# A change to a kernel

A Trainium2 kernel in raw Bass. Each change is traced through the code before it is run; then its result is given, and at the end why.

## The inputs

From the reference program:

~~~python
kernel_name = 'mk_prb_d1_jaxref_r4_b363d1'
_drawn_inputs = setup_inputs
def setup_inputs(seed: int=0):
    np.random.seed(seed)
    _w = jnp.asarray
    def _L0_attn_setup():
        import jax, jax.numpy as jnp
        import numpy as np
        BSZ, L, D, N = (2, 512, 256, 16)
        key = jax.random.key(seed)
        ks = jax.random.split(key, 6)
        x = jax.random.normal(ks[0], (BSZ, L, D), dtype=jnp.float32)
        A = -0.5 - 0.5 * jax.random.uniform(ks[1], (D, N), dtype=jnp.float32)
        s = 1.0 / np.sqrt(D)
        W_delta = jax.random.normal(ks[2], (D, D), dtype=jnp.float32) * s
        delta_bias = jnp.zeros((D,), dtype=jnp.float32)
        W_B = jax.random.normal(ks[3], (D * N, D), dtype=jnp.float32) * s
        W_C = jax.random.normal(ks[4], (D * N, D), dtype=jnp.float32) * s
        return {'x': x, 'A': A, 'W_delta': W_delta, 'delta_bias': delta_bias, 'W_B': W_B, 'W_C': W_C}
    _L0_attn_in = _L0_attn_setup()
    def _L0_ffn_setup():
        import jax, jax.numpy as jnp
        import numpy as np
        E = 8
        K = 2
        D = 256
        P = 1024
        key = jax.random.key(seed)
        ks = jax.random.split(key, 8)
        s = lambda fan_in: 1.0 / np.sqrt(fan_in)
        x = jax.random.normal(ks[0], (2, 512, D), dtype=jnp.float32)
        W1 = jax.random.normal(ks[1], (E, D, P), dtype=jnp.float32) * s(D)
        b1 = jax.random.normal(ks[2], (E, P), dtype=jnp.float32) * 0.01
        W2 = jax.random.normal(ks[3], (E, P, D), dtype=jnp.float32) * s(P)
        b2 = jax.random.normal(ks[4], (E, D), dtype=jnp.float32) * 0.01
        Wr = jax.random.normal(ks[5], (D, E), dtype=jnp.float32) * s(D)
        br = jax.random.normal(ks[6], (E,), dtype=jnp.float32) * 0.01
        return {'x': x, 'W1': W1, 'b1': b1, 'W2': W2, 'b2': b2, 'Wr': Wr, 'br': br}
    _L0_ffn_in = _L0_ffn_setup()
    _d = {'L0_attn_x': _L0_attn_in['x'], 'L0_attn_A': _L0_attn_in['A'], 'L0_attn_W_delta': _L0_attn_in['W_delta'], 'L0_attn_delta_bias': _L0_attn_in['delta_bias'], 'L0_attn_W_B': _L0_attn_in['W_B'], 'L0_attn_W_C': _L0_attn_in['W_C'], 'L0_ffn_W1': _L0_ffn_in['W1'], 'L0_ffn_b1': _L0_ffn_in['b1'], 'L0_ffn_W2': _L0_ffn_in['W2'], 'L0_ffn_b2': _L0_ffn_in['b2'], 'L0_ffn_Wr': _L0_ffn_in['Wr'], 'L0_ffn_br': _L0_ffn_in['br']}
    _x0 = _d['L0_attn_x']
    _d['L0_attn_x'] = jax.random.normal(jax.random.fold_in(jax.random.key(seed), 1), (2, 2048, 256), dtype=_x0.dtype)
    del _x0
    return _d
def setup_inputs(seed=0):
    import zlib
    import numpy as np
    out = dict(_drawn_inputs(seed))
    spreads = {'L0_attn_delta_bias': (0.0, 0.1)}
    factors = {'L0_ffn_b1': 38.052, 'L0_ffn_b2': 25.632, 'L0_ffn_br': 5.714}
    for name, (base, spread) in spreads.items():
        noise = np.random.default_rng([zlib.crc32(name.encode()), seed]).standard_normal(out[name].shape)
        drawn = base * np.exp(spread * noise) if base else spread * noise
        out[name] = jnp.asarray(drawn.astype(out[name].dtype))
    for name, factor in factors.items():
        out[name] = (out[name] * factor).astype(out[name].dtype)
    return out
~~~

## The kernel

This version passes the check below. Parts that the changes do not touch are left out, as marked.

~~~python
from contextlib import ExitStack
import concourse.bass as bass
import concourse.mybir as mybir
from concourse.alu_op_type import AluOpType as ALU
F32 = mybir.dt.float32
F16 = mybir.dt.float16
I32 = mybir.dt.int32
U32 = mybir.dt.uint32
ACT = mybir.ActivationFunctionType
AX = mybir.AxisListType
P = 128
B, L, D = 2, 2048, 256
T = B * L
N = 16
E = 8
F = 1024
KC = D // P
FC = F // P
NT = T // P
CH = 512
CT = CH // P
NCH = T // CH
RCH = L // CH
EPS = 1e-5
WSCALE = 64.0
BT = 256
BS = BT // P
NBLK = 2 * T // BT + E - 1
NSLOT = NBLK * BT
MAXB = T // BT
BIG = 3.0e38
TILES = KC * N
PIECE = 1024
NPIECE = 4
class Chain:
    def __init__(self, eng, sem):
        self.eng, self.sem, self.n = eng, sem, 0
# ... lines 38 to 51 left out
def softplus_parts(nc, act, keep, src, z_ready, z_count, chain, chain_at, taken, ln_done):
# ... lines 53 to 59 left out
    act.wait_ge(chain, chain_at + KC)
    nc.scalar.activation(keep["zt"][:], keep["zt"][:], ACT.Exp, scale=-1.0).then_inc(chain, 1)
    act.wait_ge(chain, chain_at + (KC + 1))
    nc.scalar.activation(keep["zt"][:], keep["zt"][:], ACT.Ln, bias=1.0).then_inc(ln_done, 1)
def prologue(nc, io, keep, banks, ctx):
    def sb(name, shape, dt):
        return ctx.enter_context(nc.sbuf_tensor(name, shape, dt))
    def sem(name):
        return ctx.enter_context(nc.semaphore(name))
    GN = 2
    GW = GN * D
    NG = N // GN
    stB, stC = (keep["yall"][:, m:m + 2].rearrange("p a b c -> p (a b c)").rearrange(
        "p (r c m) -> p r c m", r=2, c=KC) for m in (0, 2))
    xall = keep["xall"]
    xcur = sb("xcur", [P, 2, CT, D], F32)
# ... lines 76 to 86 left out
    ones = sb("ones", [P, P], F16)
    tri = sb("tri", [P, P], F16)
    rev = sb("rev", [P, E], F32)
    thr = sb("thr", [P, MAXB], F32)
    blk = sb("blk", [P, NBLK], F32)
    one_r = sb("one_r", [P, NT * E], F32)
    zero = keep["yall"][:, NCH - 1, 0, 0:D]
    rel, zt, dcur = keep["rel"], keep["zt"], keep["dcur"]
    small_in = sem("small_in")
    wgrp_in = [sem("wgrp_in0"), sem("wgrp_in1")]
    x_in = [sem("x_in0"), sem("x_in1")]
    consts = sem("consts")
    zero_set = sem("zero_set")
    b_hi = sem("b_hi")
    b_lo = sem("b_lo")
    c_hi = sem("c_hi")
    c_lo = sem("c_lo")
    wd_hi = sem("wd_hi")
    wd_lo = sem("wd_lo")
    stat_chain = sem("stat_chain")
    act_chain = sem("act_chain")
    var_ready = sem("var_ready")
    std_ready = sem("std_ready")
    xn_ready = sem("xn_ready")
    xn_kept = sem("xn_kept")
    xt_ready = sem("xt_ready")
    xt_hi = sem("xt_hi")
    xt_lo = sem("xt_lo")
    gap_ready = sem("gap_ready")
    gap_exp = sem("gap_exp")
    cnt_ready = sem("cnt_ready")
    cnt_sum = sem("cnt_sum")
    sc_ready = sem("sc_ready")
    z_ready = sem("z_ready")
    z_chain = sem("z_chain")
    ln_ready = sem("ln_ready")
    delta_ready = sem("delta_ready")
    wb_v = io["WBT"].rearrange("(c p) m -> p c m", p=P)
    wc_v = io["WCT"].rearrange("(c p) m -> p c m", p=P)
    x_v = io["x"].rearrange("b (i p) d -> p b i d", p=P)
    WB = keep["WB"][:].rearrange("p h c n d -> p h c (n d)")
    WC = keep["WC"][:].rearrange("p h c n d -> p h c (n d)")
    xT = keep["xT"]
    def router_sb(name):
        return sb(name, [P, NT, E], F32)
    sc, oh1, oh2, tmp = router_sb("sc"), router_sb("oh1"), router_sb("oh2"), router_sb("tmp")
    mx = sb("mx", [P, 2, NT], F32)
    top = sb("top", [P, NT], F32)
    M = sb("M", [P, E, NT], F32)
    cs = sb("cs", [P, E, NT], F32)
    rowc = sb("rowc", [P, E], F16)
    before = sb("before", [P, E], F32)
# ... lines 139 to 144 left out
    ebf = sb("ebf", [P, NBLK], F32)
    def xt_at(part, kc, i, par, lo=0, n=CH):
        return xT[:, bass.ds(i * 2 + par, 1), part, kc, lo:lo + n].squeeze(1)
    block = ctx.enter_context(nc.Block())
    @block.sync
    def _(sp):
        for b in range(B):
            sp.dma_start(xall[:, b * NT // B:(b + 1) * NT // B, :], x_v[:, b, :, :]).then_inc(x_in[b], 16)
        sp.dma_start(stWd[:], io["WdT"].rearrange("(c p) m -> p c m", p=P)).then_inc(small_in, 16)
        sp.dma_start(stWr[:], io["Wr"].rearrange("(c p) m -> p c m", p=P)).then_inc(small_in, 16)
        sp.dma_start(brb[:], io["br"].partition_broadcast(P)).then_inc(small_in, 16)
        sp.dma_start(keep["A"][:], io["A"].rearrange("(h p) n -> p h n", p=P)).then_inc(small_in, 16)
        sp.dma_start(keep["dbias"][:], io["dbias"]).then_inc(small_in, 16)
        with sp.Fori(0, NG // 2) as i:
            for par in range(2):
                sp.wait_ge(b_lo, i * 2 + (par + 1))
                sp.wait_ge(c_lo, i * 2 + (par + 1))
                at = i * (2 * GW) + par * GW
                sp.dma_start(stB[:, par], wb_v[:, :, bass.ds(at, GW)]).then_inc(wgrp_in[par], 16)
                sp.dma_start(stC[:, par], wc_v[:, :, bass.ds(at, GW)]).then_inc(wgrp_in[par], 16)
        sp.wait_ge(zero_set, 1)
        sp.dma_start(io["xs"].rearrange("(p r) d -> p r d", p=P),
                     zero.unsqueeze(1).broadcast_to([P, NSLOT // P, D])).then_inc(keep["zeros_out"], 16)
    @block.gpsimd
    def _(pool):
        pool.sem_inc(c_lo, 2)
        pool.sem_inc(xn_kept, 2)
        nc.gpsimd.memset(zero, 0.0).then_inc(zero_set, 1)
        nc.gpsimd.memset(ident[:], 0.0)
        nc.gpsimd.memset(tri[:], 1.0)
        nc.gpsimd.memset(ones[:], 1.0)
        nc.gpsimd.memset(one_r[:], 1.0).then_inc(consts, 1)
        pool.wait_ge(consts, 1)
        nc.gpsimd.affine_select(out=ident[:], in_=ident[:], compare_op=ALU.not_equal, fill=1.0, base=0,
                                pattern=[[-1, P]], channel_multiplier=1)
        nc.gpsimd.affine_select(out=tri[:], in_=tri[:], compare_op=ALU.is_gt, fill=0.0, base=0,
                                pattern=[[1, P]], channel_multiplier=-1)
        nc.gpsimd.iota(rev[:], pattern=[[-1, E]], base=E, channel_multiplier=0,
                       allow_small_or_imprecise_dtypes=True)
        nc.gpsimd.iota(thr[:], pattern=[[BT, MAXB]], base=0, channel_multiplier=0,
                       allow_small_or_imprecise_dtypes=True)
        nc.gpsimd.iota(blk[:], pattern=[[1, NBLK]], base=0, channel_multiplier=0,
                       allow_small_or_imprecise_dtypes=True).then_inc(consts, 1)
        with pool.Fori(0, NG // 2) as i:
            for par in range(2):
                pool.wait_ge(xn_ready, i * 2 + (par + 1))
                nc.gpsimd.tensor_copy(xall[:, bass.ds(i * (2 * CT) + par * CT, CT), :], xcur[:, par]).then_inc(xn_kept, 1)
                pool.wait_ge(c_hi, i * 2 + (par + 1))
                at = i * (2 * GW) + par * GW
                nc.gpsimd.tensor_tensor(WC[:, 1, :, bass.ds(at, GW)], stC[:, par], WC[:, 0, :, bass.ds(at, GW)],
                                        ALU.subtract).then_inc(c_lo, 1)
        pool.wait_ge(ln_ready, 1)
        nc.gpsimd.tensor_tensor(dcur[:, 0], rel[:, 0], zt[:, 0], ALU.add).then_inc(delta_ready, 1)
        pool.wait_ge(delta_ready, 1)
    @block.scalar
    def _(act):
        act.wait_ge(small_in, 80)
        nc.scalar.activation(stWd[:], stWd[:], ACT.Copy, scale=WSCALE).then_inc(act_chain, 1)
        nc.scalar.activation(stWr[:], stWr[:], ACT.Copy, scale=WSCALE).then_inc(act_chain, 1)
        act.wait_ge(act_chain, 2)
        nc.scalar.activation(Wd[:, 0], stWd[:], ACT.Copy).then_inc(wd_hi, 1)
        nc.scalar.activation(Wr[:, 0], stWr[:], ACT.Copy).then_inc(wd_hi, 1)
        act.wait_ge(var_ready, 1)
        nc.scalar.activation(va[:], vb[:], ACT.Sqrt).then_inc(std_ready, 1)
        def weight_group(i, par):
            at = i * (2 * GW) + par * GW
            act.wait_ge(wgrp_in[par], i * 32 + 32)
            nc.scalar.activation(stC[:, par], stC[:, par], ACT.Copy, scale=WSCALE).then_inc(act_chain, 1)
            nc.scalar.activation(WB[:, 0, :, bass.ds(at, GW)], stB[:, par], ACT.Copy, scale=WSCALE).then_inc(b_hi, 1)
            act.wait_ge(act_chain, i * 2 + (par + 3))
            nc.scalar.activation(WC[:, 0, :, bass.ds(at, GW)], stC[:, par], ACT.Copy).then_inc(c_hi, 1)
        with act.Fori(0, NCH // 2) as i:
            for par in range(2):
                weight_group(i, par)
                for kc in range(KC):
                    act.wait_ge(xt_ready, i * (2 * KC) + ((par + 2) * KC + kc + 1))
                    nc.scalar.activation(xt_at(0, kc, i, par), banks[par * KC + kc][:], ACT.Copy).then_inc(xt_hi, 1)
        softplus_parts(nc, act, keep, banks[4:6], z_ready, 1, z_chain, 0, None, ln_ready)
        act.wait_ge(gap_ready, 1)
        nc.scalar.activation(keep["w"][:, 1, :], keep["w"][:, 0, :], ACT.Exp).then_inc(gap_exp, 1)
    @block.vector
    def _(dve):
        v = nc.vector
        dve.sem_inc(b_lo, 2)
        dve.sem_inc(xt_lo, 2 * KC)
        for b in range(B):
            dve.wait_ge(x_in[b], 16)
            with dve.Fori(b * (NT // B // 4), (b + 1) * (NT // B // 4)) as i:
                for q in range(4):
                    one = bass.ds(i * 4 + q, 1)
                    v.bn_stats(stats[:, one, :].rearrange("p a b -> p (a b)"),
                               xall[:, one, :].rearrange("p a b -> p (a b)")).then_inc(stat_chain, 1)
        ch = Chain(dve, stat_chain)
        ch.n = NT
# ... lines 239 to 258 left out
        with dve.Fori(0, NCH // 2) as i:
            for par in range(2):
                dve.wait_ge(xn_kept, i * 2 + (par + 1))
                dve.wait_ge(xt_ready, i * (2 * KC) + KC * (par + 1))
                for q in range(CT):
                    t = i * (2 * CT) + (par * CT + q)
                    ins = v.tensor_scalar(xcur[:, par, q, :], xall[:, bass.ds(t, 1), :].rearrange("p a b -> p (a b)"),
                                          mean[:, bass.ds(t, 1)], rstd[:, bass.ds(t, 1)],
                                          ALU.subtract, ALU.mult)
                ins.then_inc(xn_ready, 1)
            for par in range(2):
                at = i * (2 * GW) + par * GW
                dve.wait_ge(b_hi, i * 2 + (par + 1))
                v.scalar_tensor_tensor(WB[:, 1, :, bass.ds(at, GW)], stB[:, par], WSCALE, WB[:, 0, :, bass.ds(at, GW)],
                                       ALU.mult, ALU.subtract).then_inc(b_lo, 1)
                for kc in range(KC):
                    dve.wait_ge(xt_hi, i * (2 * KC) + (par * KC + kc + 1))
# ... lines 276 to 298 left out
        last = cs[:, :, NT - 1]
# ... lines 300 to 321 left out
        ch.run(v.tensor_scalar(keep["eblk"][:], ebf[:], float(E - 1), None, ALU.min))
# ... lines 323 to 327 left out
    def _(pe):
        mm = nc.tensor.matmul
        pe.sem_inc(xt_ready, 2 * KC)
        pe.wait_ge(consts, 2)
        pe.wait_ge(wd_lo, 2)
        with pe.Fori(0, NCH // 2) as i:
            for par in range(2):
                pe.wait_ge(xn_ready, i * 2 + par + 1)
                pe.wait_ge(xt_lo, i * (2 * KC) + KC * (par + 1))
                for kc in range(KC):
                    for q in range(CT):
                        ins = nc.tensor.transpose(banks[par * KC + kc][:, q * P:(q + 1) * P],
                                                  xcur[:, par, q, kc * P:(kc + 1) * P], ident[:])
                    ins.then_inc(xt_ready, 1)
            for par in range(2):
                at = i * (2 * CH) + par * CH
                pe.wait_ge(xt_lo, i * (2 * KC) + (par + 3) * KC)
                for q in range(CT):
                    n = 0
                    for kc in range(KC):
                        for a, b in ((0, 0), (0, 1), (1, 0), (1, 1)):
                            n += 1
                            ins = mm(banks[6][:, bass.ds(i * (2 * CT * E) + (par * CT + q) * E, E)],
                                     xt_at(a, kc, i, par, q * P, P), Wr[:, b, kc, :],
                                     start=(n == 1), stop=(n == 4 * KC))
                ins.then_inc(sc_ready, 1)
        project_z(nc, keep, banks[4:6], 0, z_ready)
        pe.wait_ge(cnt_ready, 1)
        mm(banks[7][:, 0:E], tri[:], rowc[:], start=True, stop=True)
        mm(banks[7][:, E:2 * E], ones[:], rowc[:], start=True, stop=True).then_inc(cnt_sum, 1)
def scan_phase(nc, io, keep, banks, ctx, row):
    split_weights, combine = row == 0, row == 1
    def sb(name, shape, dt):
        return ctx.enter_context(nc.sbuf_tensor(f"{name}_{row}", shape, dt))
    def sem(name):
        return ctx.enter_context(nc.semaphore(f"{name}_{row}"))
    AR = 4
# ... lines 365 to 372 left out
    xT, WB, WC, A = keep["xT"], keep["WB"], keep["WC"], keep["A"]
# ... lines 374 to 389 left out
    U_CR, UX_CR, H_CR, HC_CR, ACC_CR, ST_CR, D_CR = 2, 1, AR, 2, 1, AR, 1
    ACCS = TILES - KC
    Z_AT, Z_LOG, D_NEXT, D_HERE = 3, 6, 20, 2
# ... lines 393 to 401 left out
    if combine:
# ... lines 403 to 405 left out
        xres = sb("xres", [P, 2, CT, D], F32)
        ob = sb("ob", [P, 2, CT, D], F32)
        sidx = sb("sidx", [P, 2, 2, CT], U32)
        ycur_done = sem("ycur_done")
        idx_done = sem("idx_done")
        turned = sem("turned")
        gathered = [sem("gathered0"), sem("gathered1")]
        xres_in = [sem("xres_in0"), sem("xres_in1")]
        o_ready = sem("o_ready")
        o_step = sem("o_step")
        o_used = sem("o_used")
        out_sent = [sem("out_sent0"), sem("out_sent1")]
    STEPS = 2 * CT
    def tile(s):
        return s // N, s % N
    def chunk(t, c):
        return t[:, bass.ds(c + row * RCH, 1)].squeeze(1)
    def group_chunk(c, g, last):
        return NCH - 1 if last and g == 0 else c + 3 * g
    def group_at(c, g, last):
        return c * 2 + (1 - g if last else g)
    def group_tiles(c, g, last):
        return bass.ds(group_chunk(c, g, last) * CT, CT)
    def chunks(eng, body):
        if combine:
            with eng.Fori(0, RCH - 1) as c:
                body(c, False)
            body(RCH - 1, True)
        else:
            with eng.Fori(0, RCH) as c:
                body(c, False)
    PIECES = E * NPIECE // RCH
    EPC = E // RCH
    STRIDE = TILES // PIECES
    def store_piece(sp, c, k):
        ex = c * EPC + k // NPIECE
        sp.wait_ge(p_lo, c * PIECES + (k + 1 + 2))
        sp.dma_start(io["wsplit"][bass.ds(ex, 1), :, k % NPIECE, :, :].rearrange("a p h f -> p (a h) f"),
                     whl[:, k % 2]).then_inc(piece_out[k % 2], 16)
    block = ctx.enter_context(nc.Block())
    @block.sync
    def _(sp):
        if split_weights:
            with sp.Fori(0, RCH) as c:
                for k in range(PIECES):
                    par = k % 2
                    ex = c * EPC + k // NPIECE
                    pc = k % NPIECE
                    sp.wait_ge(p_lo, c * PIECES + (k + 1))
                    if pc < KC:
                        src = io["W1"][bass.ds(ex, 1), pc * P:(pc + 1) * P, :].rearrange("a p f -> p (a f)")
                        sp.dma_start(wst[:, par, :], src).then_inc(piece_in[par], 16)
                    else:
                        fc = (pc - KC) * (FC // 2)
                        src = io["W2"][bass.ds(ex, 1), fc * P:(fc + FC // 2) * P, :]\
                            .rearrange("a (c p) d -> p (a c) d", p=P)
                        sp.dma_start(wst[:, par, :].rearrange("p (c d) -> p c d", d=D), src).then_inc(piece_in[par], 16)
                    if k >= 1:
                        store_piece(sp, c, k - 1)
                store_piece(sp, c, PIECES - 1)
            for par in range(2):
                sp.wait_ge(piece_out[par], (RCH * PIECES // 2 + 1) * 16)
        def body(c, last):
            order = (1, 0) if last else (0, 1)
            for g in order:
                sp.wait_ge(o_used, c * 2 + (g + 1))
                sp.dma_start(xres[:, g], io["x_tok"][:, group_tiles(c, g, last), :]).then_inc(xres_in[g], 16)
            for g in order:
                sp.wait_ge(o_ready, group_at(c, g, last) + 1)
                sp.dma_start(io["out_tok"][:, group_tiles(c, g, last), :], ob[:, g]).then_inc(out_sent[g], 16)
        if combine:
            chunks(sp, body)
            for g in range(2):
                sp.wait_ge(out_sent[g], (RCH + 1) * 16)
    @block.scalar
    def _(act):
        act.sem_inc(state_saved, ST_CR)
        if split_weights:
            act.wait_ge(keep["zeros_out"], 16)
        act.sem_inc(z_taken, KC)
        def save_state(c, s):
            act.wait_ge(h_done, c * TILES + (s + 1 + H_CR))
            nc.scalar.activation(state[:, s:s + 1], hb[:, s % AR, CH - 1:CH], ACT.Copy).then_inc(state_saved, 1)
        def body(c, last):
            for s in range(TILES):
                hf, n = tile(s)
                if n == 0:
                    act.wait_ge(delta_done, c * 2 + (hf + 1))
                act.wait_ge(h_done, c * TILES + (s + 1))
                nc.scalar.activation(aexp[:, s % AR], dcur[:, hf, :], ACT.Exp,
                                     scale=A[:, hf, n:n + 1]).then_inc(a_ready, 1)
                if s >= 3:
                    save_state(c, s - 3)
                if s == Z_LOG and not last:
                    act.wait_ge(delta_done, c * 2 + 2)
                    softplus_parts(nc, act, keep, Ops, z_ready, c + 1, z_chain, c * (KC + 1), z_taken, ln_done)
                if split_weights and s % STRIDE == 1:
                    k = s // STRIDE
                    par = k % 2
                    act.wait_ge(piece_in[par], (c * (PIECES // 2) + (k // 2 + 1)) * 16)
                    nc.scalar.activation(wst[:, par, :], wst[:, par, :], ACT.Copy, scale=WSCALE).then_inc(p_scaled, 1)
                    act.wait_ge(piece_out[par], (c * (PIECES // 2) + (k // 2 + 1)) * 16)
                    act.wait_ge(p_scaled, c * PIECES + (k + 1))
                    nc.scalar.activation(whl[:, par, 0, :], wst[:, par, :], ACT.Copy).then_inc(p_hi, 1)
                if combine and s in (5, 19) and not (last and s == 5):
                    take_y(c, s // 19, last)
            for s in range(TILES - 3, TILES):
                save_state(c, s)
            if last:
                take_y(c, 0, last)
        def take_y(c, g, last):
            act.wait_ge(acc_done, (c + (1 if last and g == 0 else 0)) * ACCS + 1)
            act.wait_ge(turned, group_at(c, g, last) + 1)
            nc.scalar.activation(ycur[:, g], yall[:, bass.ds(group_chunk(c, g, last), 1)].squeeze(1), ACT.Copy,
                                 scale=1.0 / (WSCALE * WSCALE)).then_inc(ycur_done, 1)
        chunks(act, body)
    @block.gpsimd
    def _(pool):
        pool.sem_inc(ux_done, UX_CR)
        pool.sem_inc(delta_done, D_CR)
        if split_weights:
            pool.sem_inc(p_lo, 2)
            pool.sem_inc(piece_out[0], 16)
            pool.sem_inc(piece_out[1], 16)
            pool.wait_ge(keep["zeros_out"], 16)
        if combine:
            pool.sem_inc(out_sent[0], 16)
            pool.sem_inc(out_sent[1], 16)
        def body(c, last, scatter=()):
            pool.wait_ge(ux_done, c * TILES + 1)
            nc.gpsimd.tensor_tensor(x32[:], chunk(xT, c)[:, 0], chunk(xT, c)[:, 1], ALU.add).then_inc(x32_done, 1)
            pool.wait_ge(x32_done, c + 1)
            if combine:
                pool.wait_ge(o_used, c * 2 + 2)
                for g in range(2):
                    ins = nc.gpsimd.tensor_copy(sidx[:, g], keep["slot"][:, :, group_tiles(c, g, last)])
                ins.then_inc(idx_done, 1)
                pool.wait_ge(idx_done, c + 1)
            for s in range(TILES):
                hf, n = tile(s)
                pool.wait_ge(u_done, c * TILES + (s + 1 + U_CR))
                pool.wait_ge(h_done, c * TILES + (s + AR - 1))
                nc.gpsimd.tensor_tensor(uxb[:, s % 2], ub[:, s % 2], x32[:, hf], ALU.mult).then_inc(ux_done, 1)
                if s == D_HERE:
                    pool.wait_ge(a_ready, c * TILES + 1)
                    nc.gpsimd.tensor_tensor(dcur[:, 1], rel[:, 1], zt[:, 1], ALU.add).then_inc(delta_done, 1)
                if s == D_NEXT and not last:
                    pool.wait_ge(a_ready, c * TILES + N)
                    pool.wait_ge(ln_done, c + 1)
                    nc.gpsimd.tensor_tensor(dcur[:, 0], rel[:, 0], zt[:, 0], ALU.add).then_inc(delta_done, 1)
                if split_weights and s % STRIDE == 3:
                    k = s // STRIDE
                    par = k % 2
                    pool.wait_ge(p_hi, c * PIECES + (k + 1))
                    nc.gpsimd.tensor_tensor(whl[:, par, 1, :], wst[:, par, :], whl[:, par, 0, :],
                                            ALU.subtract).then_inc(p_lo, 1)
                for i, k in scatter[s:s + 1]:
                    nc.gpsimd.indirect_dma_start(
                        out=io["xs"], out_offset=bass.IndirectOffsetOnAxis(keep["slot"][:, k, i:i + 1], 0),
                        in_=keep["xall"][:, i, :], in_offset=None).then_inc(keep["scattered"], 16)
                if combine and s < 4 * CT:
                    g, q, k = s // (2 * CT), s % (2 * CT) // 2, s % 2
                    nc.gpsimd.indirect_dma_start(
                        out=gat[:, g, q, k, :], out_offset=None, in_=io["ys"],
                        in_offset=bass.IndirectOffsetOnAxis(sidx[:, g, k, q:q + 1], 0)).then_inc(gathered[g], 16)
        if split_weights:
            todo = [(i, k) for i in range(NT) for k in range(2)]
            straight = len(todo) // TILES
            for c in range(straight):
                body(c, False, todo[c * TILES:(c + 1) * TILES])
            with pool.Fori(straight, RCH) as c:
                body(c, False)
            pool.wait_ge(keep["scattered"], len(todo) * 16)
        else:
            chunks(pool, body)
    @block.vector
    def _(dve):
        v = nc.vector
        dve.sem_inc(u_done, U_CR)
        dve.sem_inc(h_done, H_CR)
        dve.sem_inc(hc_done, HC_CR)
        dve.sem_inc(acc_done, ACC_CR)
        if combine:
            dve.sem_inc(o_used, 2)
            dve.sem_inc(o_step, STEPS)
        v.memset(state[:], 0.0)
        def u_op(c, s):
            dve.wait_ge(a_ready, c * TILES + (s + 1))
            dve.wait_ge(B_ready, c * TILES + (s + 1))
            v.scalar_tensor_tensor(ub[:, s % 2], aexp[:, s % AR], -1.0, Bps[s % 2][:], ALU.add,
                                   ALU.mult).then_inc(u_done, 1)
        def scan_op(c, s):
            dve.wait_ge(ux_done, c * TILES + (s + 1 + UX_CR))
            dve.wait_ge(state_saved, c * TILES + (s + 1))
            v.tensor_tensor_scan(hb[:, s % AR], aexp[:, s % AR], uxb[:, s % 2], state[:, s:s + 1],
                                 ALU.mult, ALU.add).then_inc(h_done, 1)
        def hc_op(c, s):
            hf, n = tile(s)
            dve.wait_ge(C_ready, c * TILES + (s + 1))
            dve.wait_ge(h_done, c * TILES + (s + 1 + H_CR))
            dst = Yps[hf][:] if n == 0 else hcb[:, s % 2]
            v.scalar_tensor_tensor(dst, hb[:, s % AR], keep["rA"][:, hf, n:n + 1], Cps[s % 2][:], ALU.mult,
                                   ALU.mult).then_inc(hc_done, 1)
        def acc_op(c, s):
            hf, n = tile(s)
            if n == 0:
                return
            dve.wait_ge(hc_done, c * TILES + (s + 1 + HC_CR))
            dve.wait_ge(acc_done, c * ACCS + (hf * (N - 1) + n - 1 + ACC_CR))
            dst = chunk(yall, c)[:, hf] if n == N - 1 else Yps[hf][:]
            v.tensor_tensor(dst, Yps[hf][:], hcb[:, s % 2], ALU.add).then_inc(acc_done, 1)
        def out_op(c, g, k, last):
            q = k % CT
            at = group_at(c, g, last)
            tok = bass.ds(group_chunk(c, g, last) * CT + q, 1)
            if k < CT:
                if k == 0:
                    dve.wait_ge(gathered[g], c * (2 * CT * 16) + 2 * CT * 16)
                    dve.wait_ge(out_sent[g], c * 16 + 16)
                    dve.wait_ge(turned, at + 3)
                v.scalar_tensor_tensor(ob[:, g, q], gat[:, g, q, 0], keep["w"][:, 0, tok],
                                       Ops[q // 2][:, q % 2 * D:(q % 2 + 1) * D], ALU.mult, ALU.add).then_inc(o_step, 1)
            elif k < STEPS:
                dve.wait_ge(o_step, at * STEPS + (q + 1 + STEPS))
                v.scalar_tensor_tensor(ob[:, g, q], gat[:, g, q, 1], keep["w"][:, 1, tok], ob[:, g, q],
                                       ALU.mult, ALU.add).then_inc(o_step, 1)
            else:
                dve.wait_ge(xres_in[g], c * 16 + 16)
                dve.wait_ge(o_step, at * STEPS + 2 * STEPS)
                v.tensor_tensor(ob[:, g], ob[:, g], xres[:, g], ALU.add).then_inc(o_ready, 1)
                dve.wait_ge(o_ready, at + 1)
                dve.sem_inc(o_used, 1)
        def body(c, last):
            for s in range(TILES):
                u_op(c, s)
                if s >= 1:
                    scan_op(c, s - 1)
                if s >= 2:
                    acc_op(c, s - 2)
                if s >= 1:
                    hc_op(c, s - 1)
                if combine and not last and 10 <= s <= 10 + STEPS:
                    out_op(c, 0, s - 10, last)
                if combine and s >= 23:
                    out_op(c, 1, s - 23, last)
            scan_op(c, TILES - 1)
            acc_op(c, TILES - 2)
            hc_op(c, TILES - 1)
            acc_op(c, TILES - 1)
            if last:
                for k in range(STEPS + 1):
                    out_op(c, 0, k, last)
        chunks(dve, body)
    @block.tensor
    def _(pe):
        mm = nc.tensor.matmul
        if combine:
            pe.sem_inc(turned, 2)
        def project(bank, W, c, s, done):
            hf, n = tile(s)
            k = 0
            for kc in range(KC):
                for a, b in ((0, 0), (0, 1), (1, 0)):
                    k += 1
                    ins = mm(bank[:], W[:, a, kc, n, hf * P:(hf + 1) * P], chunk(xT, c)[:, b, kc, :],
                             start=(k == 1), stop=(k == 3 * KC))
            ins.then_inc(done, 1)
        def project_c(c, s):
            pe.wait_ge(hc_done, c * TILES + (s + 1))
            project(Cps[s % 2], WC, c, s, C_ready)
        def turn(c, g, last):
            pe.wait_ge(ycur_done, group_at(c, g, last) + 1)
            pe.wait_ge(o_step, group_at(c, g, last) * STEPS + CT)
            pe.wait_ge(z_taken, (c + (0 if last else 1)) * KC + KC)
            for q in range(CT):
                for hf in range(KC):
# ... lines 682 to 685 left out
        def body(c, last):
            for s in range(TILES):
                pe.wait_ge(u_done, c * TILES + (s + 1))
                project(Bps[s % 2], WB, c, s, B_ready)
                if s >= 1:
                    project_c(c, s - 1)
                if s == Z_AT and not last:
                    if combine:
                        pe.wait_ge(o_step, c * (2 * STEPS) + CT)
                    pe.wait_ge(z_taken, c * KC + KC)
                    project_z(nc, keep, Ops, c + (row * RCH + 1), z_ready)
                if combine and s == 8 and not last:
                    turn(c, 0, last)
                if combine and s == 21:
                    turn(c, 1, last)
            project_c(c, TILES - 1)
            if last:
                turn(c, 0, last)
        chunks(pe, body)
def expert_phase(nc, io, keep, banks, ctx):
    def sb(name, shape, dt):
        return ctx.enter_context(nc.sbuf_tensor(name, shape, dt))
    def sem(name):
        return ctx.enter_context(nc.semaphore(name))
# ... lines 710 to 720 left out
    w1_in = [sem("w1_in0"), sem("w1_in1")]
# ... lines 722 to 733 left out
    PAIRS = FC // 2
    xs_v = io["xs"].rearrange("(b s p) d -> p b s d", s=BS, p=P)
    ys_v = io["ys"].rearrange("(b s p) d -> p b s d", s=BS, p=P)
    block = ctx.enter_context(nc.Block())
    @block.sync
    def _(sp):
        def load(b, par):
            ex = sp.value_load(keep["eblk"][0:1, bass.ds(b, 1)], min_val=0, max_val=E - 1)
            sp.wait_ge(T_done, b + 1)
            sp.dma_start(xb[:, par], xs_v[:, bass.ds(b, 1)].rearrange("p b s d -> p (b s) d")).then_inc(xb_in[par], 16)
            sp.wait_ge(H_done, b * PAIRS + PAIRS)
            sp.wait_ge(gelu_done, b * FC + FC)
            sp.dma_start(w1[:, par], io["wsplit"][bass.ds(ex, 1), :, 0:KC].rearrange("a p c h f -> p (a c) h f"))\
                .then_inc(w1_in[par], 16)
            sp.dma_start(b1[:, par], io["b1"][bass.ds(ex, 1)].rearrange("a p c -> p (a c)")).then_inc(w1_in[par], 16)
        def store(b, par):
            sp.wait_ge(y_taken, b + (1 + 2))
            sp.dma_start(ys_v[:, bass.ds(b, 1)].rearrange("p b s d -> p (b s) d"), yo[:, par]).then_inc(y_out[par], 16)
        sp.sem_inc(y_out[0], 16)
        sp.sem_inc(y_out[1], 16)
        sp.wait_ge(keep["scattered"], 2 * NT * 16)
        load(0, 0)
        load(1, 1)
        with sp.Fori(0, NBLK // 2 - 1) as i:
            for par in range(2):
                load(i * 2 + (2 + par), par)
                store(i * 2 + par, par)
        load(NBLK - 1, 0)
        store(NBLK - 3, 0)
        store(NBLK - 2, 1)
        store(NBLK - 1, 0)
        sp.wait_ge(y_out[0], (NBLK // 2 + 2) * 16)
        sp.wait_ge(y_out[1], (NBLK // 2 + 1) * 16)
    @block.gpsimd
    def _(pool):
        def load(b, par):
            ex = pool.value_load(keep["eblk"][0:1, bass.ds(b, 1)], min_val=0, max_val=E - 1)
            pool.wait_ge(y_taken, b + 1)
            pool.dma_start(w2[:, par].rearrange("p c h f d -> p c h (f d)"),
                           io["wsplit"][bass.ds(ex, 1), :, KC:NPIECE].rearrange("a p c h f -> p (a c) h f"))\
                .then_inc(w2_in[par], 16)
            pool.dma_start(b2[:, par], io["b2"][bass.ds(ex, 1), :].broadcast_to([P, D])).then_inc(w2_in[par], 16)
        with pool.Fori(0, NBLK // 2) as i:
            for par in range(2):
                load(i * 2 + par, par)
        load(NBLK - 1, 0)
    @block.tensor
    def _(pe):
        mm = nc.tensor.matmul
# ... lines 783 to 793 left out
        def hidden(b, par, half):
            pe.wait_ge(xlo_done, b + 1 + 2)
            pe.wait_ge(w1_in[par], half * 32 + 32)
            for fc in range(FC):
                if fc % 2 == 0:
# ... lines 799 to 837 left out
    def _(act):
        act.sem_inc(gelu_done, 2 * FC)
        def x_high(b, par):
            act.wait_ge(T_done, b + 1 + 2)
            act.wait_ge(H_done, b * PAIRS + PAIRS)
            nc.scalar.activation(xbt[:, par, 0].rearrange("p c s -> p (c s)"), Tps[par][:], ACT.Copy).then_inc(xhi_done, 1)
        def gelus(b, par, half):
            act.wait_ge(w1_in[par], half * 32 + 32)
            for fc in range(FC):
                if fc % 2 == 0:
                    act.wait_ge(H_done, b * PAIRS + (fc // 2 + 1 + 2 * PAIRS))
                if fc % (FC // 2) == 0:
                    act.wait_ge(hlo_done, b * 2 + (fc // (FC // 2) + 1 + 2))
                nc.scalar.activation(h32[:, fc, :], Hps[fc // 2][:, fc % 2 * BT:(fc % 2 + 1) * BT],
                                     ACT.Gelu_apprx_tanh, bias=b1[:, par, fc:fc + 1],
                                     scale=1.0 / WSCALE).then_inc(gelu_done, 1)
        x_high(0, 0)
        with act.Fori(0, NBLK // 2) as i:
            gelus(i * 2, 0, i)
            x_high(i * 2 + 1, 1)
            gelus(i * 2 + 1, 1, i)
            x_high(i * 2 + 2, 0)
        gelus(NBLK - 1, 0, NBLK // 2)
    @block.vector
    def _(dve):
        v = nc.vector
        dve.sem_inc(xlo_done, 2)
        dve.sem_inc(hlo_done, 4)
        dve.sem_inc(y_taken, 2)
        def x_low(b, par):
            dve.wait_ge(xhi_done, b + 1)
            v.tensor_tensor(xbt[:, par, 1].rearrange("p c s -> p (c s)"), Tps[par][:],
                            xbt[:, par, 0].rearrange("p c s -> p (c s)"), ALU.subtract).then_inc(xlo_done, 1)
        def split_h(b, par):
            dve.wait_ge(Y_done, b + 1)
            for q in range(2):
                fs = slice(q * (FC // 2), (q + 1) * (FC // 2))
                dve.wait_ge(gelu_done, b * FC + ((q + 1) * (FC // 2) + 2 * FC))
                v.tensor_copy(hs[:, par, 0, fs, :], h32[:, fs, :]).then_inc(hhi_done, 1)
                dve.wait_ge(hhi_done, b * 2 + (q + 1))
                v.tensor_tensor(hs[:, par, 1, fs, :], h32[:, fs, :], hs[:, par, 0, fs, :],
                                ALU.subtract).then_inc(hlo_done, 1)
        def take_y(b, par, half):
            dve.wait_ge(Y_done, b + 1 + 2)
            dve.wait_ge(y_out[par], half * 16 + 16)
            v.scalar_tensor_tensor(yo[:, par], Yps[par][:].rearrange("p (s d) -> p s d", d=D), 1.0 / WSCALE,
                                   b2[:, par].unsqueeze(1).broadcast_to([P, BS, D]), ALU.mult,
                                   ALU.add).then_inc(y_taken, 1)
        x_low(0, 0)
        split_h(0, 0)
        x_low(1, 1)
        with dve.Fori(0, NBLK // 2 - 1) as i:
            split_h(i * 2 + 1, 1)
            x_low(i * 2 + 2, 0)
            take_y(i * 2, 0, i)
            split_h(i * 2 + 2, 0)
            x_low(i * 2 + 3, 1)
            take_y(i * 2 + 1, 1, i)
        split_h(NBLK - 2, 1)
        x_low(NBLK - 1, 0)
        take_y(NBLK - 3, 0, NBLK // 2 - 1)
        split_h(NBLK - 1, 0)
        take_y(NBLK - 2, 1, NBLK // 2 - 1)
        take_y(NBLK - 1, 0, NBLK // 2)
def program(nc, io):
    io["xs"] = nc.dram_tensor("xs", [NSLOT, D], F32).ap()
    io["ys"] = nc.dram_tensor("ys", [NSLOT, D], F32).ap()
    io["wsplit"] = nc.dram_tensor("wsplit", [E, P, NPIECE, 2, PIECE], F16).ap()
    io["x_tok"] = io["x"].rearrange("b (i p) d -> p (b i) d", p=P)
    io["out_tok"] = io["out"].rearrange("b (i p) d -> p (b i) d", p=P)
    with ExitStack() as ctx:
        keep = {}
        def kp(name, shape, dt):
            keep[name] = ctx.enter_context(nc.sbuf_tensor(f"k_{name}", shape, dt))
# ... lines 912 to 926 left out
        keep["scattered"] = ctx.enter_context(nc.semaphore("scattered"))
        keep["zeros_out"] = ctx.enter_context(nc.semaphore("zeros_out"))
        banks = [ctx.enter_context(nc.psum_tensor(f"bank{i}", [P, 512], F32)) for i in range(8)]
        with ExitStack() as rows:
            keep["xall"] = rows.enter_context(nc.sbuf_tensor("xall", [P, NT, D], F32))
# ... lines 932 to 939 left out
def kernel(**inputs):
# ... lines 941 to 960 left out
    io = {k: nc.dram_tensor(f"in_{k}", v.shape, mybir.dt.from_np(v.dtype), kind="ExternalInput").ap()
          for k, v in arrays.items()}
    io["out"] = nc.dram_tensor("out", (B, L, D), F32, kind="ExternalOutput").ap()
# ... lines 964 to 967 left out
~~~

## The check

Each version is built for the chip and then run in the instruction-level simulator with its race detector on. The run must end, and the outputs must be finite and agree with the reference within bounds. A version can fail by a data race, a semaphore race, a deadlock, NaN or inf, wrong values, a read of memory that it has not written, or a refusal by the build. The simulator fills memory that was never written with NaN and refuses most reads of bytes that still belong to an earlier tile. The race detector takes semaphore waits and drains, with what follows from them, as order. Queue order serves between TensorE's matmuls and transposes, except in the row-tile case below; on another engine it does not order a compute instruction's write after an earlier compute instruction's read, whatever the distance. It also counts as data races, when nothing orders them, two engines on one PSUM bank and 32-partition quadrant, reads included; two matmuls from different row tiles of one tiling mode into one bank and quadrant; and two Pool instructions in which different Q7 cores both read or both write the same 16 partitions, the cores being counted from each operand's start partition. A wait on an engine's compute instruction covers its earlier compute instructions. Most reads of SBUF or PSUM bytes last written under another tensor's name are refused, padding included.

## Change 1, to the kernel above

~~~diff
--- before.py
+++ after.py
@@ -94,7 +94,8 @@
     rel, zt, dcur = keep["rel"], keep["zt"], keep["dcur"]
     small_in = sem("small_in")
     wgrp_in = [sem("wgrp_in0"), sem("wgrp_in1")]
-    x_in = [sem("x_in0"), sem("x_in1")]
+    XP = 4
+    x_in = [sem(f"x_in{k}") for k in range(XP)]
     consts = sem("consts")
     zero_set = sem("zero_set")
     b_hi = sem("b_hi")
@@ -109,6 +110,7 @@
     std_ready = sem("std_ready")
     xn_ready = sem("xn_ready")
     xn_kept = sem("xn_kept")
+    c_scaled = sem("c_scaled")
     xt_ready = sem("xt_ready")
     xt_hi = sem("xt_hi")
     xt_lo = sem("xt_lo")
@@ -123,7 +125,6 @@
     delta_ready = sem("delta_ready")
     wb_v = io["WBT"].rearrange("(c p) m -> p c m", p=P)
     wc_v = io["WCT"].rearrange("(c p) m -> p c m", p=P)
-    x_v = io["x"].rearrange("b (i p) d -> p b i d", p=P)
     WB = keep["WB"][:].rearrange("p h c n d -> p h c (n d)")
     WC = keep["WC"][:].rearrange("p h c n d -> p h c (n d)")
     xT = keep["xT"]
@@ -148,8 +149,9 @@
     block = ctx.enter_context(nc.Block())
     @block.sync
     def _(sp):
-        for b in range(B):
-            sp.dma_start(xall[:, b * NT // B:(b + 1) * NT // B, :], x_v[:, b, :, :]).then_inc(x_in[b], 16)
+        for k in range(XP):
+            tiles = slice(k * NT // XP, (k + 1) * NT // XP)
+            sp.dma_start(xall[:, tiles, :], io["x_tok"][:, tiles, :]).then_inc(x_in[k], 16)
         sp.dma_start(stWd[:], io["WdT"].rearrange("(c p) m -> p c m", p=P)).then_inc(small_in, 16)
         sp.dma_start(stWr[:], io["Wr"].rearrange("(c p) m -> p c m", p=P)).then_inc(small_in, 16)
         sp.dma_start(brb[:], io["br"].partition_broadcast(P)).then_inc(small_in, 16)
@@ -168,7 +170,6 @@
     @block.gpsimd
     def _(pool):
         pool.sem_inc(c_lo, 2)
-        pool.sem_inc(xn_kept, 2)
         nc.gpsimd.memset(zero, 0.0).then_inc(zero_set, 1)
         nc.gpsimd.memset(ident[:], 0.0)
         nc.gpsimd.memset(tri[:], 1.0)
@@ -187,9 +188,9 @@
                        allow_small_or_imprecise_dtypes=True).then_inc(consts, 1)
         with pool.Fori(0, NG // 2) as i:
             for par in range(2):
-                pool.wait_ge(xn_ready, i * 2 + (par + 1))
-                nc.gpsimd.tensor_copy(xall[:, bass.ds(i * (2 * CT) + par * CT, CT), :], xcur[:, par]).then_inc(xn_kept, 1)
                 pool.wait_ge(c_hi, i * 2 + (par + 1))
+                nc.gpsimd.tensor_scalar(stC[:, par], stC[:, par], WSCALE, 0.0, ALU.mult, ALU.add).then_inc(c_scaled, 1)
+                pool.wait_ge(c_scaled, i * 2 + (par + 1))
                 at = i * (2 * GW) + par * GW
                 nc.gpsimd.tensor_tensor(WC[:, 1, :, bass.ds(at, GW)], stC[:, par], WC[:, 0, :, bass.ds(at, GW)],
                                         ALU.subtract).then_inc(c_lo, 1)
@@ -209,10 +210,8 @@
         def weight_group(i, par):
             at = i * (2 * GW) + par * GW
             act.wait_ge(wgrp_in[par], i * 32 + 32)
-            nc.scalar.activation(stC[:, par], stC[:, par], ACT.Copy, scale=WSCALE).then_inc(act_chain, 1)
             nc.scalar.activation(WB[:, 0, :, bass.ds(at, GW)], stB[:, par], ACT.Copy, scale=WSCALE).then_inc(b_hi, 1)
-            act.wait_ge(act_chain, i * 2 + (par + 3))
-            nc.scalar.activation(WC[:, 0, :, bass.ds(at, GW)], stC[:, par], ACT.Copy).then_inc(c_hi, 1)
+            nc.scalar.activation(WC[:, 0, :, bass.ds(at, GW)], stC[:, par], ACT.Copy, scale=WSCALE).then_inc(c_hi, 1)
         with act.Fori(0, NCH // 2) as i:
             for par in range(2):
                 weight_group(i, par)
@@ -225,11 +224,12 @@
     @block.vector
     def _(dve):
         v = nc.vector
+        dve.sem_inc(xn_kept, 2)
         dve.sem_inc(b_lo, 2)
         dve.sem_inc(xt_lo, 2 * KC)
-        for b in range(B):
-            dve.wait_ge(x_in[b], 16)
-            with dve.Fori(b * (NT // B // 4), (b + 1) * (NT // B // 4)) as i:
+        for k in range(XP):
+            dve.wait_ge(x_in[k], 16)
+            with dve.Fori(k * NT // XP // 4, (k + 1) * NT // XP // 4) as i:
                 for q in range(4):
                     one = bass.ds(i * 4 + q, 1)
                     v.bn_stats(stats[:, one, :].rearrange("p a b -> p (a b)"),
@@ -266,6 +266,8 @@
                                           mean[:, bass.ds(t, 1)], rstd[:, bass.ds(t, 1)],
                                           ALU.subtract, ALU.mult)
                 ins.then_inc(xn_ready, 1)
+                dve.wait_ge(xn_ready, i * 2 + (par + 1))
+                v.tensor_copy(xall[:, bass.ds(i * (2 * CT) + par * CT, CT), :], xcur[:, par]).then_inc(xn_kept, 1)
             for par in range(2):
                 at = i * (2 * GW) + par * GW
                 dve.wait_ge(b_hi, i * 2 + (par + 1))
@@ -413,7 +415,6 @@
         xres_in = [sem("xres_in0"), sem("xres_in1")]
         o_ready = sem("o_ready")
         o_step = sem("o_step")
-        o_used = sem("o_used")
         out_sent = [sem("out_sent0"), sem("out_sent1")]
     STEPS = 2 * CT
     def tile(s):
@@ -434,9 +435,13 @@
         else:
             with eng.Fori(0, RCH) as c:
                 body(c, False)
+    def add_x(eng, ops, c, g, last):
+        eng.wait_ge(xres_in[g], c * 16 + 16)
+        eng.wait_ge(o_step, group_at(c, g, last) * STEPS + 2 * STEPS)
+        ops.tensor_tensor(ob[:, g], ob[:, g], xres[:, g], ALU.add).then_inc(o_ready, 1)
     PIECES = E * NPIECE // RCH
     EPC = E // RCH
-    STRIDE = TILES // PIECES
+    STRIDE = 3
     def store_piece(sp, c, k):
         ex = c * EPC + k // NPIECE
         sp.wait_ge(p_lo, c * PIECES + (k + 1 + 2))
@@ -468,10 +473,10 @@
         def body(c, last):
             order = (1, 0) if last else (0, 1)
             for g in order:
-                sp.wait_ge(o_used, c * 2 + (g + 1))
+                sp.wait_ge(o_ready, c * 2 + (g + 1))
                 sp.dma_start(xres[:, g], io["x_tok"][:, group_tiles(c, g, last), :]).then_inc(xres_in[g], 16)
             for g in order:
-                sp.wait_ge(o_ready, group_at(c, g, last) + 1)
+                sp.wait_ge(o_ready, group_at(c, g, last) + 3)
                 sp.dma_start(io["out_tok"][:, group_tiles(c, g, last), :], ob[:, g]).then_inc(out_sent[g], 16)
         if combine:
             chunks(sp, body)
@@ -499,7 +504,7 @@
                 if s == Z_LOG and not last:
                     act.wait_ge(delta_done, c * 2 + 2)
                     softplus_parts(nc, act, keep, Ops, z_ready, c + 1, z_chain, c * (KC + 1), z_taken, ln_done)
-                if split_weights and s % STRIDE == 1:
+                if split_weights and s % STRIDE == 1 and s // STRIDE < PIECES:
                     k = s // STRIDE
                     par = k % 2
                     act.wait_ge(piece_in[par], (c * (PIECES // 2) + (k // 2 + 1)) * 16)
@@ -531,12 +536,13 @@
         if combine:
             pool.sem_inc(out_sent[0], 16)
             pool.sem_inc(out_sent[1], 16)
+            pool.sem_inc(o_ready, 2)
         def body(c, last, scatter=()):
             pool.wait_ge(ux_done, c * TILES + 1)
             nc.gpsimd.tensor_tensor(x32[:], chunk(xT, c)[:, 0], chunk(xT, c)[:, 1], ALU.add).then_inc(x32_done, 1)
             pool.wait_ge(x32_done, c + 1)
             if combine:
-                pool.wait_ge(o_used, c * 2 + 2)
+                pool.wait_ge(o_ready, c * 2 + 2)
                 for g in range(2):
                     ins = nc.gpsimd.tensor_copy(sidx[:, g], keep["slot"][:, :, group_tiles(c, g, last)])
                 ins.then_inc(idx_done, 1)
@@ -553,16 +559,20 @@
                     pool.wait_ge(a_ready, c * TILES + N)
                     pool.wait_ge(ln_done, c + 1)
                     nc.gpsimd.tensor_tensor(dcur[:, 0], rel[:, 0], zt[:, 0], ALU.add).then_inc(delta_done, 1)
-                if split_weights and s % STRIDE == 3:
+                if split_weights and s % STRIDE == 2 and s // STRIDE < PIECES:
                     k = s // STRIDE
                     par = k % 2
                     pool.wait_ge(p_hi, c * PIECES + (k + 1))
                     nc.gpsimd.tensor_tensor(whl[:, par, 1, :], wst[:, par, :], whl[:, par, 0, :],
                                             ALU.subtract).then_inc(p_lo, 1)
-                for i, k in scatter[s:s + 1]:
+                for i, k in scatter[s // 2:s // 2 + 1] if s % 2 == 0 else ():
                     nc.gpsimd.indirect_dma_start(
                         out=io["xs"], out_offset=bass.IndirectOffsetOnAxis(keep["slot"][:, k, i:i + 1], 0),
                         in_=keep["xall"][:, i, :], in_offset=None).then_inc(keep["scattered"], 16)
+                if combine and s == 19 and not last:
+                    add_x(pool, nc.gpsimd, c, 0, last)
+                if combine and s == 31:
+                    add_x(pool, nc.gpsimd, c, 1, last)
                 if combine and s < 4 * CT:
                     g, q, k = s // (2 * CT), s % (2 * CT) // 2, s % 2
                     nc.gpsimd.indirect_dma_start(
@@ -570,11 +580,8 @@
                         in_offset=bass.IndirectOffsetOnAxis(sidx[:, g, k, q:q + 1], 0)).then_inc(gathered[g], 16)
         if split_weights:
             todo = [(i, k) for i in range(NT) for k in range(2)]
-            straight = len(todo) // TILES
-            for c in range(straight):
-                body(c, False, todo[c * TILES:(c + 1) * TILES])
-            with pool.Fori(straight, RCH) as c:
-                body(c, False)
+            for c in range(RCH):
+                body(c, False, todo[c * len(todo) // RCH:(c + 1) * len(todo) // RCH])
             pool.wait_ge(keep["scattered"], len(todo) * 16)
         else:
             chunks(pool, body)
@@ -586,7 +593,6 @@
         dve.sem_inc(hc_done, HC_CR)
         dve.sem_inc(acc_done, ACC_CR)
         if combine:
-            dve.sem_inc(o_used, 2)
             dve.sem_inc(o_step, STEPS)
         v.memset(state[:], 0.0)
         def u_op(c, s):
@@ -630,11 +636,7 @@
                 v.scalar_tensor_tensor(ob[:, g, q], gat[:, g, q, 1], keep["w"][:, 1, tok], ob[:, g, q],
                                        ALU.mult, ALU.add).then_inc(o_step, 1)
             else:
-                dve.wait_ge(xres_in[g], c * 16 + 16)
-                dve.wait_ge(o_step, at * STEPS + 2 * STEPS)
-                v.tensor_tensor(ob[:, g], ob[:, g], xres[:, g], ALU.add).then_inc(o_ready, 1)
-                dve.wait_ge(o_ready, at + 1)
-                dve.sem_inc(o_used, 1)
+                add_x(dve, v, c, g, last)
         def body(c, last):
             for s in range(TILES):
                 u_op(c, s)
@@ -644,10 +646,10 @@
                     acc_op(c, s - 2)
                 if s >= 1:
                     hc_op(c, s - 1)
-                if combine and not last and 10 <= s <= 10 + STEPS:
+                if combine and not last and 10 <= s < 10 + STEPS:
                     out_op(c, 0, s - 10, last)
-                if combine and s >= 23:
-                    out_op(c, 1, s - 23, last)
+                if combine and 22 <= s < 22 + STEPS:
+                    out_op(c, 1, s - 22, last)
             scan_op(c, TILES - 1)
             acc_op(c, TILES - 2)
             hc_op(c, TILES - 1)
@@ -737,10 +739,11 @@
     block = ctx.enter_context(nc.Block())
     @block.sync
     def _(sp):
-        def load(b, par):
-            ex = sp.value_load(keep["eblk"][0:1, bass.ds(b, 1)], min_val=0, max_val=E - 1)
+        def load_slots(b, par):
             sp.wait_ge(T_done, b + 1)
             sp.dma_start(xb[:, par], xs_v[:, bass.ds(b, 1)].rearrange("p b s d -> p (b s) d")).then_inc(xb_in[par], 16)
+        def load_w1(b, par):
+            ex = sp.value_load(keep["eblk"][0:1, bass.ds(b, 1)], min_val=0, max_val=E - 1)
             sp.wait_ge(H_done, b * PAIRS + PAIRS)
             sp.wait_ge(gelu_done, b * FC + FC)
             sp.dma_start(w1[:, par], io["wsplit"][bass.ds(ex, 1), :, 0:KC].rearrange("a p c h f -> p (a c) h f"))\
@@ -752,16 +755,24 @@
         sp.sem_inc(y_out[0], 16)
         sp.sem_inc(y_out[1], 16)
         sp.wait_ge(keep["scattered"], 2 * NT * 16)
-        load(0, 0)
-        load(1, 1)
-        with sp.Fori(0, NBLK // 2 - 1) as i:
-            for par in range(2):
-                load(i * 2 + (2 + par), par)
-                store(i * 2 + par, par)
-        load(NBLK - 1, 0)
-        store(NBLK - 3, 0)
-        store(NBLK - 2, 1)
-        store(NBLK - 1, 0)
+        load_slots(0, 0)
+        load_w1(0, 0)
+        load_slots(1, 1)
+        load_w1(1, 1)
+        load_slots(2, 0)
+        load_w1(2, 0)
+        load_slots(3, 1)
+        with sp.Fori(0, (NBLK - 5) // 2) as i:
+            for m in range(2):
+                load_w1(i * 2 + (m + 3), (m + 1) % 2)
+                load_slots(i * 2 + (m + 4), m)
+                store(i * 2 + m, m)
+        load_w1(NBLK - 2, 1)
+        load_slots(NBLK - 1, 0)
+        store(NBLK - 5, 0)
+        load_w1(NBLK - 1, 0)
+        for b in range(NBLK - 4, NBLK):
+            store(b, b % 2)
         sp.wait_ge(y_out[0], (NBLK // 2 + 2) * 16)
         sp.wait_ge(y_out[1], (NBLK // 2 + 1) * 16)
     @block.gpsimd
@@ -773,6 +784,7 @@
                            io["wsplit"][bass.ds(ex, 1), :, KC:NPIECE].rearrange("a p c h f -> p (a c) h f"))\
                 .then_inc(w2_in[par], 16)
             pool.dma_start(b2[:, par], io["b2"][bass.ds(ex, 1), :].broadcast_to([P, D])).then_inc(w2_in[par], 16)
+        pool.wait_ge(w1_in[0], 32)
         with pool.Fori(0, NBLK // 2) as i:
             for par in range(2):
                 load(i * 2 + par, par)
~~~

### Trace

1. Hunks in order.
   - `x_in` becomes four semaphores (`XP = 4`).
   - `c_scaled` is added and `x_v` removed. The x load goes through `io["x_tok"]` in four slices.
   - The credit `xn_kept` += 2 moves from Pool to DVE. Pool's copy to `xall` is removed, and Pool gains an in-place scale of `stC`.
   - ACT drops its in-place scale of `stC` and scales inside the `WC` high copy.
   - DVE loops over four x pieces and gains the copy `xcur` to `xall`.
   - `o_used` is removed. `add_x` is a helper called on Pool or DVE, and `STRIDE` becomes 3.
   - SP and Pool wait on `o_ready` with a credit of 2 and an out threshold of `+ 3`.
   - Piece guards change, scatters go on even `s`, and Pool's row-0 loop is unrolled.
   - Pool runs `add_x` at s = 19 and s = 31; DVE runs it only for the last group 0. `out_op(c, 1, ...)` starts at s = 22.
   - Expert SP splits `load` in two and reorders. Pool waits `w1_in[0]` >= 32.

2. x load. NT = 32, so slices are 0:8, 8:16, 16:24 and 24:32. `x_tok` is set in `program` from `"b (i p) d -> p (b i) d"`, which is the same tile order as before. The DVE loops run 0..2, 2..4, 4..6 and 6..8 with four tiles each: 32 `bn_stats`, which agrees with `ch.n = NT`. Each piece is guarded by its own semaphore at 16. Closed.

3. `stC`. Does Pool's in-place scale race ACT's read? ACT's `WC[:, 0]` copy increments `c_hi`, and Pool waits `c_hi` at 1, 2, ..., 8 before scaling. The subtract then waits `c_scaled` at the same count, which the Trainium skill asks of dependent Pool instructions where cores differ. SP reloads `stC` only after `c_lo`, which has a credit of 2. ACT's high part is fp16(64x), as before. The other printed wait on `act_chain` is `>= 2`, served by the two small weights. Closed.

4. `xall` copy on DVE. The four `tensor_scalar` reads of `xall` end with `xn_ready`; DVE waits that count and then copies four tiles back. A wait on the last instruction covers the earlier ones, so both the overwrite and the read of `xcur` are ordered. The next rewrite of `xcur[:, par]` waits `xn_kept` at i*2+par+1, where the credit of 2 makes it the copy from one trip before. It also waits PE's `xt_ready`. Both credit and increments come from DVE. Closed.

5. Weight pieces. PIECES = 8*4/4 = 8 and STRIDE = 3. ACT acts at s = 1, 4, ..., 22 and Pool at s = 2, 5, ..., 23, with k = 0..7 in both. Can Pool stall ACT? For k, Pool at 3k+2 waits ACT's 3k+1, whose `save_state(c, 3k-2)` needs scan 3k-2. The `uxb` for that scan was issued by Pool earlier. SP's load of k needs `p_lo` k+1 with credit 2, that is, piece k-2 done. No cycle.

6. Scatter. `todo` has 64 entries, 16 per chunk, at s = 0, 2, ..., 30 with index s//2 = 0..15. All 64 are issued, and the wait is 64*16. Every one is sent.

7. Expert loads. NBLK = 32+7 = 39. Before the loop: slots 0..3 and w1 0..2. The loop has (39-5)//2 = 17 trips. Trip 0: w1 3 (par 1), slots 4 (par 0), store 0; then w1 4, slots 5, store 1. Trip 16 ends with w1 36, slots 37, store 33. The tail is w1 37, slots 38, store 34, w1 38, stores 35..38. Parities match. Before store j, SP needs gelus of block j+1. `split_h(j)` comes after `take_y(j-2)`, which needs store j-4, already issued. Final `y_out[0]` is (20+1)*16 = 336 = (19+2)*16. The PE order is among the omitted lines. No cycle shows in the printed lines.

8. `add_x` on Pool, ordinary chunks. At c = 0: credit 2, `add_x(0, 0)` makes `o_ready` 3 and SP waits 0+3. `add_x(0, 1)` makes 4 and SP waits 1+3. For c = 1, the `xres` reloads wait 3 and 4, so both old reads are over. Pool waits for `o_step` 16 at s = 19; DVE reaches that at its s = 17, whose scan of tile 16 uses a `uxb` issued earlier. At s = 31 the group-1 steps end at DVE's s = 29. No deadlock. Operands are fp32 SBUF tensors, legal on Pool. `ob[:, g]` is rewritten only after `out_sent[g]`.

9. Last chunk, c = 3. The credit plus six adds give `o_ready` = 8 at its start. SP takes order (1, 0): it waits 8 and loads `xres[:, 1]`, waits 7 and loads `xres[:, 0]`. It then waits `group_at(3, 1, True) + 3` = 6+3 = 9 and sends `ob[:, 1]`, and finally waits 7+3 = 10 and sends `ob[:, 0]`. Who supplies 9? Group 1 is `add_x(pool, nc.gpsimd, c, 1, last)` at s = 31. Group 0 is `add_x(dve, v, c, g, last)` from `for k in range(STEPS + 1)`. So two engines increment `o_ready` here. Is DVE's increment ordered after Pool's?

10. DVE's waits on that path.
   - `xres_in[0]` >= 64 comes from a load SP issues before its wait for 9.
   - `o_step` >= 7*8+16 = 72 counts DVE's own steps.
   - `out_sent[0]` >= 64 is the credit plus chunks 0..2.
   - `turned` >= 10 goes back to PE's `o_step` >= 60, to `z_taken`, and to ACT's `ycur_done`, `acc_done` and `turned`. The body of `turn` is partly omitted, but its printed waits name none of `o_ready`.
   - `gathered[0]` counts gathers issued at s < 8.
   - `scan_op(c, TILES - 1)` waits for Pool's `uxb` of s = 31, which precedes Pool's `add_x` in the stream.

   Pool's `add_x(3, 1)` waits only for `xres_in[1]` and `o_step` >= 64, never for DVE's last add. Neither increment follows the other. The old code had both on DVE, with `dve.wait_ge(o_ready, at + 1)` between groups; that went with `o_used`.

11. Consequence: SP's wait for 9 can be met by DVE's group-0 increment while Pool's add into `ob[:, 1]` is unfinished. The DMA of `ob[:, 1]` would then read bytes being written. In time, Pool's add probably comes first, since DVE still has the tail, turn and eight steps to run. That is timing and not order. The wait for 10 needs both increments and is sound.

12. Forecast. Steps 2 to 8 close. The one fault is the 9-wait on `o_ready`, which increments from Pool and DVE can both meet; it is present on every schedule. The unordered read of `ob[:, 1]` is its data-side shadow, and likely values would still be right. A semaphore race is the expected report.

Verdict before the run: it fails with a semaphore race (chance of passing: 6 in 100).

### Result

The version failed with a semaphore race.

~~~text
SemaphoreRace: DVE (I-6742) increments semaphore 197:o_ready_1 from 9 to 10 and is not ordered after SP (I-4773)'s wait for it >= 9, which can be met by Pool (I-5624) (incremented it to 9) and also by this update: on hardware the wait may pass after either.
~~~

## Trying a fix

Steps 9 to 11 found it. SP's wait for 9 on `o_ready_1` counts Pool's `add_x(3, 1)`, yet DVE's `add_x(3, 0)`, incrementing 9 to 10, could meet it first. DVE must take Pool's count before adding; the removed `dve.wait_ge(o_ready, at + 1)` had followed adds all on DVE.

~~~diff
--- before.py
+++ after.py
@@ -637,4 +637,5 @@
                                        ALU.mult, ALU.add).then_inc(o_step, 1)
             else:
+                dve.wait_ge(o_ready, at + 2)
                 add_x(dve, v, c, g, last)
         def body(c, last):
~~~

Only the last group 0 reaches this branch, with `at` = 7, so DVE waits for 9: two credits and seven Pool adds. Its increment then follows every one that SP's wait counted. Pool's last add needs `xres_in[1]` and DVE's group-1 steps, all issued before the new wait, so no cycle appears. The other `o_ready` waits count only credits and Pool adds, or all 10. A fault hidden in the expert phase or in left-out lines remains the main risk. Chance of passing: 85 in 100.

The patched version passed the check.

The run confirms that the new wait closes the reported race and ends without deadlock; it was not run on a chip. This is a cure that keeps the change. It gives up only the possible overlap of the two last adds, and the printed `o_ready` waits show no other place to mend. The forecast's "all issued before the new wait" is not assured for the `xres_in[1]` load: SP issues it, needing `o_ready` >= 8, not DVE's wait.

## Why change 1 failed

The rule, which goes further than the message's wording: an increment that a wait for at least a count did not count is safe when it is ordered after that wait, or after the increments that the wait counted. DVE's closing add had neither order. The patch gives it the second.

Before the change both adds sat on DVE, with `dve.wait_ge(o_ready, at + 1)` after each, so each later increment followed the earlier ones.

A chip can be harmed. The Trainium skill's architecture page says engines run in parallel and synchronise only through semaphores, so an early DVE increment would let the DMA send `ob[:, 1]` before the residual is fully added.

The trace in hindsight. Steps 9 and 10 decided it, and they hold. Step 11's "Pool's add probably comes first" was a guess about timing. The message agrees for this run. Step 12's "likely values would still be right" was not tested, since the failing version stopped at the race.

Steps 7 and 10 rested partly on left-out lines, the expert PE order and the body of `turn`. The patched version leaves both as the change made them, and its run reported nothing there. No second fault showed. The unordered read of `ob[:, 1]` is closed by the same wait, since SP's 9 now always includes Pool's group-1 add.

To carry over. When a step that increments a counting semaphore moves to another engine, check every call that stays behind, special last-iteration paths included. If two engines increment one semaphore, a wait for at least a count below the full total is safe when every increment that it does not mean to count is ordered after it, or after the increments that it does count. Otherwise give the second engine a semaphore of its own, or wait for the full total.
